# A change to a kernel

A Trainium2 kernel in raw Bass. Each change is traced through the code before it is run; then its result is given, and at the end why.

## The inputs

From the reference program:

~~~python
kernel_name = 'mk_conv_preact_d2_conv_nhwc768_r2_3e757d'
~~~

The reference program's inputs, by name, type and shape:

~~~text
x: float32 [4, 32, 32, 384]
L0_conv_in_proj_w: float32 [384, 384]
L0_conv_conv_w: float32 [192, 1, 3, 3]
L0_conv_conv_b: float32 [192]
L0_conv_x_proj_w: float32 [4, 56, 192]
L0_conv_dt_projs_w: float32 [4, 192, 24]
L0_conv_dt_projs_b: float32 [4, 192]
L0_conv_A_logs: float32 [768, 16]
L0_conv_Ds: float32 [768]
L0_conv_out_norm_g: float32 [192]
L0_conv_out_norm_b: float32 [192]
L0_conv_out_proj_w: float32 [384, 192]
L1_conv_router_w: float32 [4, 384]
L1_conv_router_b: float32 [4]
L1_conv_fc1_w: float32 [4, 96, 384]
L1_conv_fc1_b: float32 [4, 96]
L1_conv_fc2_w: float32 [4, 384, 96]
L1_conv_fc2_b: float32 [4, 384]
~~~

## The kernel

This version passes the check below. Parts that the changes do not touch are left out, as marked.

~~~python
from contextlib import ExitStack
import concourse.bass as bass
from concourse import mybir
F32 = mybir.dt.float32
BF16 = mybir.dt.bfloat16
ALU = mybir.AluOpType
ACT = mybir.ActivationFunctionType
AX_X = mybir.AxisListType.X
P = 128
BATCH = 4
HW = 32
L = HW * HW
C = 384
NC = C // P
DI = 192
HALF = DI - P
N = 16
R = 24
DIRS = 4
KIND = 3
PAIRS = BATCH // 2
TT = L // P
PAD = HW + 2
EXPERTS = 4
HID = 96
BANK = 512
PIECES = 3
PR = 32
UNIT = N
GROUP = 2 * UNIT
GROUPS = PAIRS * 2 * KIND
RING = 4
LAG = 3
LN2 = 0.693147
LOG_MAX = 80.0
def need(eng, semaphore, value):
    if isinstance(value, int) and value <= 0:
        return
    eng.wait_ge(semaphore, value)
def halves():
    return [slice(q * BANK, (q + 1) * BANK) for q in range(L // BANK)]
def head(nc, d):
    with ExitStack() as ctx:
        def sb(name, shape, dt=F32):
            return ctx.enter_context(nc.sbuf_tensor("h_" + name, shape, dt))
        def sem(name):
            return ctx.enter_context(nc.semaphore("h_" + name))
        eye = sb("eye", [P, P])
        win = sb("win", [P, NC, C])
        wx = sb("wx", [P, DIRS * KIND, P])
        gavg = sb("gavg", [P, NC * NC, P])
        conv_p = sb("conv_p", [P, KIND, 10])
        xin = sb("xin", [P, 2, TT, C])
        xt = sb("xt", [P, 2, NC, L])
# ... lines 55 to 73 left out
        big = [ctx.enter_context(nc.psum_tensor(f"h_big{i}", [P, L], F32)) for i in range(2)]
        pz = [ctx.enter_context(nc.psum_tensor(f"h_pz{i}", [P, BANK], F32)) for i in range(2)]
        pst = ctx.enter_context(nc.psum_tensor("h_pst", [P, BANK], F32))
# ... lines 77 to 102 left out
        def xd(pair, k):
            return pair * DIRS + k
        @block.sync
        def _(sp):
            for t, src in ((eye, d["eye"]), (win, d["win"]), (gavg, d["gavg"]), (wx, d["wx"]), (conv_p, d["conv_p"])):
                sp.dma_start(t[:], src).then_inc(weights_in, 16)
            for b in range(BATCH):
                if b >= 2:
                    sp.wait_ge(turned, NC * (b - 1))
                sp.dma_start(xin[:, b % 2], d["x"][b].rearrange("(t p) c -> p t c", p=P)).then_inc(x_in[b], 16)
            for pair in range(PAIRS):
                for b in (2 * pair, 2 * pair + 1):
                    sp.wait_ge(xt_ready, NC * (b + 1))
                    sp.dma_start(d["xt"][b].rearrange("c p l -> p c l"), xt[:, b % 2]).then_inc(xt_out[b], 16)
                sp.wait_ge(z_ready, TT * (pair + 1))
                sp.dma_start(d["sz"][pair], zt[:]).then_inc(z_out, 16)
                sp.wait_ge(xc_ready, KIND * (pair + 1))
                sp.dma_start(d["u"][pair, 0].rearrange("t p l -> p t l"), xc[:]).then_inc(u_out, 16)
                sp.wait_ge(xct_ready, KIND * (pair + 1))
                sp.dma_start(d["u"][pair, 1].rearrange("t p l -> p t l"), xct[:]).then_inc(u_out, 16)
                for k in range(DIRS):
                    i = xd(pair, k)
                    sp.wait_ge(lo_ready, i + 1)
                    for piece, t in enumerate((hi, mid, lo)):
                        for m in range(2):
                            sp.dma_start(d["bc"][pair, k, m, piece * PR:(piece + 1) * PR], t[m * PR:(m + 1) * PR, i % 2])\
                              .then_inc(bc_out[i % 2], 16)
                    sp.dma_start(d["dts"][pair, k], dts[2 * PR:P, i % 2]).then_inc(bc_out[i % 2], 16)
            for b in range(BATCH):
                sp.wait_ge(xt_out[b], 16)
            sp.wait_ge(z_out, 16 * PAIRS)
            sp.wait_ge(u_out, 32 * PAIRS)
            for i in range(2):
                sp.wait_ge(bc_out[i], 16 * 7 * PAIRS * DIRS // 2)
        @block.tensor
        def _(pe):
            pe.wait_ge(weights_in, 16 * 5)
            def transposes(pair):
                for b in (2 * pair, 2 * pair + 1):
                    pe.wait_ge(x_in[b], 16)
                    for c in range(NC):
                        i = b * NC + c
                        if b % 2 == 0 and c < 2:
                            if pair:
                                pe.wait_ge(xpad_ready, KIND * pair)
                        else:
                            pe.wait_ge(xt_ready, i - 1)
                        for t in range(TT):
                            mm = pe.transpose(big[i % 2][:, t * P:(t + 1) * P], xin[:, b % 2, t, c * P:(c + 1) * P], eye[:])
                        mm.then_inc(turned, 1)
            def group_stats(pair):
                for b in (2 * pair, 2 * pair + 1):
                    for step, src in ((0, mv), (1, chan_var)):
                        pe.wait_ge(stats, 2 * b + step + 1)
                        for co in range(NC):
                            for ci in range(NC):
                                rhs = mv[:, b, ci, 0:1] if step == 0 else chan_var[:, b, ci:ci + 1]
                                col = (b * 2 + step) * NC + co
                                mm = pe.matmul(pst[:, col:col + 1], gavg[:, ci * NC + co], rhs,
                                               start=(ci == 0), stop=(ci == NC - 1))
                        mm.then_inc(sums, 1)
            def in_proj(pair):
                pe.wait_ge(xn_ready, 2 * (pair + 1))
                pe.wait_ge(xt_ready, NC * 2 * (pair + 1))
                if pair:
                    pe.wait_ge(rest_ready, DIRS * pair)
                for kind in range(KIND):
                    i = pair * KIND + kind
# ... lines 171 to 214 left out
        def _(act):
            def copy_xt(pair):
                for b in (2 * pair, 2 * pair + 1):
                    for c in range(NC):
                        i = b * NC + c
                        act.wait_ge(turned, i + 1)
                        if b >= 2:
                            act.wait_ge(xt_out[b - 2], 16)
                            act.wait_ge(xn_ready, b - 1)
                        nc.scalar.copy(xt[:, b % 2, c], big[i % 2][:]).then_inc(xt_ready, 1)
            def root(pair):
                for b in (2 * pair, 2 * pair + 1):
                    act.wait_ge(sums, 2 * b + 2)
                    nc.scalar.activation(std[:, b], pst[:, (b * 2 + 1) * NC:(b * 2 + 2) * NC], ACT.Sqrt,
                                         bias=eps[:]).then_inc(std_ready, 1)
            def fill_xpad(pair):
                act.wait_ge(borders, 1)
                for kind in range(KIND):
                    act.wait_ge(xh_done, pair * KIND + kind + 1)
                    need(act, conv_step, pair * KIND * 9)
                    nc.scalar.copy(xpad[:, kind, 1:HW + 1, 1:HW + 1], big[kind % 2][:].rearrange("p (h w) -> p h w", h=HW))\
                      .then_inc(xpad_ready, 1)
            def silu_z(pair):
                for t in range(TT):
                    i = pair * TT + t
                    act.wait_ge(z_done, i + 1)
                    need(act, z_out, 16 * pair)
                    nc.scalar.activation(zt[:, t], pz[i % 2][:, 0:2 * DI], ACT.Silu).then_inc(z_ready, 1)
            def silu_conv(pair):
                for kind in range(KIND):
                    act.wait_ge(conv_step, (pair * KIND + kind + 1) * 9)
                    need(act, u_out, 32 * pair)
                    need(act, xct_ready, KIND * pair)
                    need(act, xd_done, DIRS * pair)
                    nc.scalar.activation(xc[:, kind], acc[:, kind], ACT.Silu, bias=conv_p[:, kind, 9:10]).then_inc(xc_ready, 1)
            def split(pair):
                for k in range(DIRS):
                    i = xd(pair, k)
                    src = big[k % 2]
                    act.wait_ge(xd_done, i + 1)
                    need(act, bc_out[i % 2], 16 * 7 * (i // 2))
                    nc.scalar.copy(dts[2 * PR:P, i % 2], src[2 * PR:P, :])
                    nc.scalar.copy(hi[:, i % 2], src[0:2 * PR, :]).then_inc(hi_ready, 1)
                    act.wait_ge(rest_ready, i + 1)
                    nc.scalar.copy(mid[:, i % 2], rest[:]).then_inc(mid_ready, 1)
            act.wait_ge(weights_in, 16 * 5)
            copy_xt(0)
            root(0)
            fill_xpad(0)
            silu_z(0)
            copy_xt(1)
            silu_conv(0)
            root(1)
            split(0)
            fill_xpad(1)
            silu_z(1)
            silu_conv(1)
            split(1)
        @block.vector
        def _(dve):
            chain = ctx.enter_context(nc.semaphore("h_chain"))
            links = [0]
            def link(ins):
                links[0] += 1
                ins.then_inc(chain, 1)
                dve.wait_ge(chain, links[0])
            link(nc.vector.memset(eps[:], 1e-5))
            def normalise(pair):
                for b in (2 * pair, 2 * pair + 1):
                    for c in range(NC):
                        dve.wait_ge(xt_ready, b * NC + c + 1)
                        for h, q in enumerate(halves()):
                            last = nc.vector.bn_stats(st[:, c, h], xt[:, b % 2, c, q])
                        link(last)
                        last = nc.vector.bn_aggr(mv[:, b, c], st[:, c].rearrange("p a s -> p (a s)"))
                    last.then_inc(stats, 1)
                    dve.wait_ge(stats, 2 * b + 1)
                    dve.wait_ge(sums, 2 * b + 1)
                    link(nc.vector.tensor_copy(gmean[:, b], pst[:, b * 2 * NC:(b * 2 + 1) * NC]))
                    link(nc.vector.tensor_tensor(dev[:, b], mv[:, b, :, 0], gmean[:, b], ALU.subtract))
                    link(nc.vector.tensor_tensor(dev[:, b], dev[:, b], dev[:, b], ALU.mult))
                    nc.vector.tensor_tensor(chan_var[:, b], mv[:, b, :, 1], dev[:, b], ALU.add).then_inc(stats, 1)
                    dve.wait_ge(std_ready, b + 1)
                    link(nc.vector.reciprocal(rstd[:, b], std[:, b]))
                    need(dve, z_done, TT * pair)
                    for c in range(NC):
                        last = nc.vector.tensor_scalar(xn[:, b % 2, c], xt[:, b % 2, c], gmean[:, b, c:c + 1],
                                                       rstd[:, b, c:c + 1], ALU.subtract, ALU.mult)
                    last.then_inc(xn_ready, 1)
            def convolve(pair):
                for kind in range(KIND):
                    dve.wait_ge(xpad_ready, pair * KIND + kind + 1)
                    need(dve, xc_ready, KIND * pair)
                    out = acc[:, kind].rearrange("p (h w) -> p h w", h=HW)
                    for tap in range(9):
                        view = xpad[:, kind, tap // 3:tap // 3 + HW, tap % 3:tap % 3 + HW]
                        w = conv_p[:, kind, tap:tap + 1]
                        at = (pair * KIND + kind) * 9 + tap
                        if tap == 0:
                            nc.vector.tensor_scalar(out, view, w, None, ALU.mult).then_inc(conv_step, 1)
                        else:
                            dve.wait_ge(conv_step, at)
                            nc.vector.scalar_tensor_tensor(out, view, w, out, ALU.mult, ALU.add).then_inc(conv_step, 1)
            def split(pair):
                for k in range(DIRS):
                    i = xd(pair, k)
                    dve.wait_ge(hi_ready, i + 1)
                    need(dve, lo_ready, i)
                    nc.vector.tensor_tensor(rest[:], big[k % 2][0:2 * PR, :], hi[:, i % 2], ALU.subtract).then_inc(rest_ready, 1)
                    dve.wait_ge(mid_ready, i + 1)
                    nc.vector.tensor_tensor(lo[:, i % 2], rest[:], mid[:, i % 2], ALU.subtract).then_inc(lo_ready, 1)
            dve.wait_ge(weights_in, 16 * 5)
            normalise(0)
            convolve(0)
            normalise(1)
            split(0)
            convolve(1)
            split(1)
        @block.gpsimd
        def _(pool):
            nc.gpsimd.memset(xpad[:], 0.0).then_inc(borders, 1)
            for pair in range(PAIRS):
                for kind in range(KIND):
                    pool.wait_ge(xc_ready, pair * KIND + kind + 1)
                    need(pool, u_out, 32 * pair)
                    need(pool, xd_done, DIRS * pair)
                    nc.gpsimd.tensor_copy(xct[:, kind].rearrange("p (w h) -> p h w", w=HW),
                                          xc[:, kind].rearrange("p (h w) -> p h w", h=HW)).then_inc(xct_ready, 1)
def scan(nc, d):
    with ExitStack() as ctx:
        def sb(name, shape, dt=F32):
            return ctx.enter_context(nc.sbuf_tensor("s_" + name, shape, dt))
        def sem(name):
            return ctx.enter_context(nc.semaphore("s_" + name))
        eye = sb("eye", [P, P])
        bc = sb("bc", [PIECES * PR, 2, 2, L], BF16)
        pick = sb("pick", [PIECES * PR, 2, N * P], BF16)
        dtr = sb("dtr", [2 * PR, 2, L])
        wdt = sb("wdt", [2 * PR, 2, P])
        par = sb("par", [P, 2, N + 3])
        u = sb("u", [P, 2, L])
        amin = sb("amin", [P, 2, N])
        aexp = sb("aexp", [P, 2, N])
        aneg = sb("aneg", [P, 2, N])
        dt_ = sb("dt", [P, 2, L])
        dtu = sb("dtu", [P, 2, L])
        ez = sb("ez", [P, L])
        rz = sb("rz", [P, L])
        lz = sb("lz", [P, L])
        qz = sb("qz", [P, L])
        a = sb("a", [P, RING, L])
        h = sb("h", [P, RING, L])
        hc = sb("hc", [P, RING, L])
        crow = sb("crow", [P, RING, L])
        dsum = sb("dsum", [P, 1])
        yout = sb("yout", [P, L])
        pb = ctx.enter_context(nc.psum_tensor("s_pb", [P, 2, L], F32))
        pc = ctx.enter_context(nc.psum_tensor("s_pc", [P, L], F32))
        py = ctx.enter_context(nc.psum_tensor("s_py", [P, L], F32))
        eye_in = sem("eye_in")
        loads = [sem(f"loads{i}") for i in range(2)]
        b_row = sem("b_row")
        c_row = sem("c_row")
        crow_ready = sem("crow_ready")
        a_ready = sem("a_ready")
        b_ready = sem("b_ready")
        h_ready = sem("h_ready")
        hc_ready = sem("hc_ready")
        y_added = sem("y_added")
        y_taken = sem("y_taken")
        y_stored = sem("y_stored")
        z_done = sem("z_done")
        z_taken = sem("z_taken")
        e_ready = sem("e_ready")
        l_ready = sem("l_ready")
        q_ready = sem("q_ready")
        s_ready = sem("s_ready")
        s2_ready = sem("s2_ready")
        s3_ready = sem("s3_ready")
        dt_ready = sem("dt_ready")
        dtu_ready = sem("dtu_ready")
        amin_ready = sem("amin_ready")
        aexp_ready = sem("aexp_ready")
        a_neg_ready = sem("a_neg_ready")
        dsum_ready = sem("dsum_ready")
        block = ctx.enter_context(nc.Block())
        def groups(eng, body):
            body(0, False)
            with eng.Fori(1, GROUPS - 1) as g:
                body(g, False)
            body(GROUPS - 1, True)
        def flow(s):
            return slice(None, None, -1) if s else slice(None)
        @block.sync
        def _(sp):
            sp.dma_start(eye[:], d["eye"]).then_inc(eye_in, 16)
            def load(s, pair, orient, kind):
                k = orient + 2 * s
                for dst, src in (
                    (bc[:, s, 0], d["bc_flat"][bass.ds((pair * DIRS + k) * 2, 1)]),
                    (bc[:, s, 1], d["bc_flat"][bass.ds((pair * DIRS + k) * 2 + 1, 1)]),
                    (pick[:, s], d["pick"][bass.ds(kind, 1)]),
                    (dtr[:, s], d["dts_flat"][bass.ds(pair * DIRS + k, 1)]),
                    (wdt[:, s], d["wdt"][bass.ds(k * KIND + kind, 1)]),
                    (par[:, s], d["par"][bass.ds(k * KIND + kind, 1)]),
                    (u[:, s], d["u_flat"][bass.ds((pair * 2 + orient) * KIND + kind, 1)]),
                ):
                    sp.dma_start(dst, src.rearrange("a p l -> p (a l)")).then_inc(loads[s], 16)
            for s in range(2):
                load(s, 0, 0, 0)
            with sp.Fori(1, GROUPS) as g:
                for s in range(2):
                    sp.wait_ge(h_ready, g * GROUP - GROUP + (s + 1) * UNIT)
                    sp.wait_ge(c_row, g * GROUP - GROUP + (s + 1) * UNIT)
                    if s == 1:
                        sp.wait_ge(y_taken, g)
                        sp.dma_start(d["y_flat"][bass.ds(g - 1, 1)].rearrange("a p l -> p (a l)"), yout[:]).then_inc(y_stored, 16)
                    po = g // KIND
                    load(s, po // 2, po % 2, g % KIND)
            sp.wait_ge(y_taken, GROUPS)
            sp.dma_start(d["y_flat"][bass.ds(GROUPS - 1, 1)].rearrange("a p l -> p (a l)"), yout[:]).then_inc(y_stored, 16)
            sp.wait_ge(y_stored, 16 * GROUPS)
        LOADED = 16 * 7
        @block.tensor
        def _(pe):
            def dt_product(g, s):
                pe.wait_ge(loads[s], (g + 1) * LOADED)
                for q in halves():
                    mm = pe.matmul(pc[:, q], wdt[:, s], dtr[:, s, q], start=True, stop=True)
                mm.then_inc(z_done, 1)
            def add_y(g, j):
                step = g * GROUP + j
                n = j % GROUP
                pe.wait_ge(hc_ready, step + 1)
                if n == 0:
                    need(pe, y_taken, g)
                for q in halves():
                    mm = pe.matmul(py[:, q], eye[:], hc[:, n % RING, q], start=(n == 0), stop=(n == GROUP - 1))
                mm.then_inc(y_added, 1)
            def body(g, last):
                for j in range(GROUP):
                    s, n = j // UNIT, j % UNIT
                    step = g * GROUP + j
                    if n == 0:
                        pe.wait_ge(loads[s], (g + 1) * LOADED)
                    need(pe, h_ready, step - 1)
                    for q in halves():
                        mm = pe.matmul(pb[:, j % 2, q], pick[:, s, n * P:(n + 1) * P], bc[:, s, 0, q], start=True, stop=True)
                    mm.then_inc(b_row, 1)
                    need(pe, crow_ready, step)
                    if n == 5 and not (last and s == 1):
                        pe.wait_ge(z_taken, g * 2 + s + 2)
                    for q in halves():
                        mm = pe.matmul(pc[:, q], pick[:, s, n * P:(n + 1) * P], bc[:, s, 1, q], start=True, stop=True)
                    mm.then_inc(c_row, 1)
                    if n == 4 and not (last and s == 1):
                        pe.wait_ge(crow_ready, step + 1)
                        dt_product(g + s, 1 - s)
                    if j >= LAG or not (isinstance(g, int) and g == 0):
                        add_y(g, j - LAG)
            pe.wait_ge(eye_in, 16)
            dt_product(0, 0)
            pe.wait_ge(z_taken, 1)
            groups(pe, body)
            for j in range(GROUP - LAG, GROUP):
                add_y(GROUPS - 1, j)
        @block.scalar
        def _(act):
            def take_z(g, s, unit):
                act.wait_ge(z_done, unit + 1)
                act.wait_ge(loads[s], (g + 1) * LOADED)
                need(act, dt_ready, unit)
                nc.scalar.activation(ez[:], pc[:], ACT.Abs, bias=par[:, s, N:N + 1]).then_inc(e_ready, 1)
                nc.scalar.activation(rz[:], pc[:], ACT.Relu, bias=par[:, s, N:N + 1]).then_inc(z_taken, 1)
            def exp_z(unit, s):
                act.wait_ge(e_ready, 2 * unit + 1)
                nc.scalar.activation(ez[:], ez[:], ACT.Exp, scale=-1.0).then_inc(e_ready, 1)
                act.wait_ge(amin_ready, unit + 1)
                nc.scalar.activation(aexp[:, s], amin[:, s], ACT.Exp).then_inc(aexp_ready, 1)
            def ln_z(unit):
                act.wait_ge(e_ready, 2 * unit + 2)
                nc.scalar.activation(lz[:], ez[:], ACT.Ln, bias=1.0).then_inc(l_ready, 1)
            def body(g, last):
                for j in range(GROUP):
                    s, n = j // UNIT, j % UNIT
                    step = g * GROUP + j
                    if n == 0:
                        act.wait_ge(dt_ready, g * 2 + s + 1)
                        act.wait_ge(a_neg_ready, g * 2 + s + 1)
                    need(act, h_ready, step - RING + 1)
                    nc.scalar.activation(a[:, j % RING], dt_[:, s], ACT.Exp, scale=aneg[:, s, n:n + 1]).then_inc(a_ready, 1)
                    need(act, hc_ready, step - RING + 1)
                    act.wait_ge(c_row, step + 1)
                    nc.scalar.copy(crow[:, j % RING], pc[:]).then_inc(crow_ready, 1)
                    if last and s == 1:
                        continue
                    if n == 4:
                        take_z(g + s, 1 - s, g * 2 + s + 1)
                    if n == 5 and not (last and s == 1):
                        exp_z(g * 2 + s + 1, 1 - s)
                    if n == 6:
                        ln_z(g * 2 + s + 1)
            act.preload_act_table_set("natural_log_exp_and_others")
            take_z(0, 0, 0)
            exp_z(0, 0)
            ln_z(0)
            groups(act, body)
        @block.vector
        def _(dve):
            def clamp_a(g, s, unit):
                dve.wait_ge(loads[s], (g + 1) * LOADED)
                nc.vector.tensor_scalar(amin[:, s], par[:, s, 0:N], LOG_MAX, None, ALU.min).then_inc(amin_ready, 1)
            def softplus_1(unit):
                dve.wait_ge(e_ready, 2 * unit + 2)
                nc.vector.tensor_scalar(qz[:], ez[:], 1.0, -1.0, ALU.add, ALU.add).then_inc(q_ready, 1)
            def softplus_2(unit, s):
                dve.wait_ge(q_ready, unit + 1)
                dve.wait_ge(l_ready, unit + 1)
                nc.vector.tensor_tensor(qz[:], lz[:], qz[:], ALU.subtract).then_inc(s_ready, 1)
                dve.wait_ge(aexp_ready, unit + 1)
                nc.vector.tensor_scalar(aneg[:, s], aexp[:, s], -1.0, None, ALU.mult).then_inc(a_neg_ready, 1)
            def softplus_3(unit, s):
                dve.wait_ge(s2_ready, unit + 1)
                nc.vector.scalar_tensor_tensor(lz[:], ez[:], LN2, qz[:], ALU.mult, ALU.max).then_inc(s3_ready, 1)
                dve.wait_ge(s3_ready, unit + 1)
                nc.vector.tensor_tensor(dt_[:, s], lz[:], rz[:], ALU.add).then_inc(dt_ready, 1)
            def take_y(g):
                dve.wait_ge(y_added, g * GROUP + GROUP)
                nc.vector.tensor_tensor(dsum[:], par[:, 1, N + 1:N + 2], par[:, 1, N + 2:N + 3], ALU.add).then_inc(dsum_ready, 1)
                dve.wait_ge(dsum_ready, g + 1)
                need(dve, y_stored, g * 16)
                nc.vector.scalar_tensor_tensor(yout[:], u[:, 1], dsum[:], py[:], ALU.mult, ALU.add).then_inc(y_taken, 1)
            def body(g, last):
                for j in range(GROUP):
                    s, n = j // UNIT, j % UNIT
                    step = g * GROUP + j
                    if n == 0:
                        dve.wait_ge(dtu_ready, g * 2 + s + 1)
                    dve.wait_ge(b_row, step + 1)
                    nc.vector.tensor_tensor(pb[:, j % 2], dtu[:, s], pb[:, j % 2], ALU.mult).then_inc(b_ready, 1)
                    dve.wait_ge(b_ready, step + 1)
                    dve.wait_ge(a_ready, step + 1)
                    need(dve, hc_ready, step - RING + 1)
                    f = flow(s)
                    nc.vector.tensor_tensor_scan(h[:, j % RING, f], a[:, j % RING, f], pb[:, j % 2, f], 0.0, ALU.mult, ALU.add)\
                      .then_inc(h_ready, 1)
                    if j == LAG and not (isinstance(g, int) and g == 0):
                        take_y(g - 1)
                    if last and s == 1:
                        continue
                    unit = g * 2 + s + 1
                    if n == 4:
                        clamp_a(g + s, 1 - s, unit)
                    if n == 6:
                        softplus_1(unit)
                    if n == 7:
                        softplus_2(unit, 1 - s)
                    if n == 9:
                        softplus_3(unit, 1 - s)
            clamp_a(0, 0, 0)
            softplus_1(0)
            softplus_2(0, 0)
            softplus_3(0, 0)
            groups(dve, body)
            take_y(GROUPS - 1)
        @block.gpsimd
        def _(pool):
            def add_e(unit):
                pool.wait_ge(s_ready, unit + 1)
                nc.gpsimd.tensor_tensor(qz[:], qz[:], ez[:], ALU.add).then_inc(s2_ready, 1)
            def times_u(unit, s):
                pool.wait_ge(dt_ready, unit + 1)
                nc.gpsimd.tensor_tensor(dtu[:, s], dt_[:, s], u[:, s], ALU.mult).then_inc(dtu_ready, 1)
            def body(g, last):
                for j in range(GROUP):
                    s, n = j // UNIT, j % UNIT
                    step = g * GROUP + j
                    pool.wait_ge(h_ready, step + 1)
                    pool.wait_ge(crow_ready, step + 1)
                    need(pool, y_added, step - RING + 1)
                    nc.gpsimd.tensor_tensor(hc[:, j % RING], h[:, j % RING], crow[:, j % RING], ALU.mult).then_inc(hc_ready, 1)
                    if last and s == 1:
                        continue
                    if n == 7:
                        add_e(g * 2 + s + 1)
                    if n == 9:
                        times_u(g * 2 + s + 1, 1 - s)
            add_e(0)
            times_u(0, 0)
            groups(pool, body)
def tail(nc, d):
    with ExitStack() as ctx:
        def sb(name, shape, dt=F32):
            return ctx.enter_context(nc.sbuf_tensor("t_" + name, shape, dt))
        def sem(name):
            return ctx.enter_context(nc.semaphore("t_" + name))
        eye = sb("eye", [P, P])
        gavg = sb("gavg", [P, NC * NC, P])
        wout = sb("wout", [P, 2, C])
        gam = sb("gam", [P, DI])
        bet = sb("bet", [P, DI])
        wr = sb("wr", [P, NC, EXPERTS])
        rb = sb("rb", [P, EXPERTS])
        w1 = sb("w1", [P, NC, C])
        b1 = sb("b1", [P, NC])
        w2 = sb("w2", [P, NC, C])
        b2 = sb("b2", [EXPERTS, C])
# ... lines 622 to 651 left out
        big = [ctx.enter_context(nc.psum_tensor(f"t_big{i}", [P, L], F32)) for i in range(3)]
        small = [ctx.enter_context(nc.psum_tensor(f"t_small{i}", [P, BANK], F32)) for i in range(2)]
        weights_in = sem("weights_in")
        NW = 12
# ... lines 656 to 687 left out
        def _(sp):
            sp.dma_start(eye[:], d["eye"]).then_inc(weights_in, 16)
            for pair in range(PAIRS):
                need(sp, sum_ready, KIND * pair)
                sp.dma_start(y0[:], d["y_flat"][(pair * 2) * KIND:(pair * 2 + 1) * KIND].rearrange("t p l -> p t l")).then_inc(y_in, 16)
                sp.dma_start(y1[:], d["y_flat"][(pair * 2 + 1) * KIND:(pair * 2 + 2) * KIND].rearrange("t p l -> p t l")).then_inc(y_in, 16)
                need(sp, yln, 4 * pair)
                sp.dma_start(sz[:].rearrange("p t b c -> p t (b c)"), d["sz"][pair]).then_inc(sz_in, 16)
                if pair == 0:
                    for t, src in ((gavg, d["gavg"]), (wout, d["wout"]), (wr, d["wr"]), (w1, d["w1"]), (b1, d["b1"]),
                                   (w2, d["w2"]), (b2, d["b2"]), (spread, d["spread"]),
                                   (gam, d["ln_g"].partition_broadcast(P)), (bet, d["ln_b"].partition_broadcast(P)),
                                   (rb, d["rb"].partition_broadcast(P))):
                        sp.dma_start(t[:], src).then_inc(weights_in, 16)
                for b in (2 * pair, 2 * pair + 1):
                    need(sp, x1_ready, NC * b)
                    sp.dma_start(xt[:], d["xt"][b].rearrange("c p l -> p c l")).then_inc(xt_in, 16)
                    for t in range(TT):
                        i = b * TT + t
                        sp.wait_ge(out_ready, i + 1)
                        sp.dma_start(d["out"][b, t * P:(t + 1) * P, :], out[:, i % 4]).then_inc(out_stored[i % 4], 16)
            for i in range(4):
                sp.wait_ge(out_stored[i], 16 * BATCH * TT // 4)
        @block.tensor
        def _(pe):
            pe.wait_ge(weights_in, 16 * NW)
            for pair in range(PAIRS):
                for t in range(TT):
# ... lines 716 to 720 left out
                    for kind in range(KIND):
                        mm = pe.transpose(small[i % 2][:, kind * P:(kind + 1) * P], yg[:, kind, t * P:(t + 1) * P], eye[:])
                    mm.then_inc(yt_done, 1)
                for kind in range(KIND):
# ... lines 725 to 730 left out
                for b in (2 * pair, 2 * pair + 1):
# ... lines 732 to 740 left out
                    for step in range(2):
                        pe.wait_ge(stats, 2 * b + step + 1)
                        if step == 0:
                            need(pe, out_ready, TT * b)
# ... lines 745 to 796 left out
        def _(act):
            act.wait_ge(weights_in, 16 * NW)
            for pair in range(PAIRS):
                for t in range(TT):
                    i = pair * TT + t
                    act.wait_ge(yt_done, i + 1)
                    need(act, back_done, KIND * pair)
                    src = small[i % 2]
                    nc.scalar.copy(yt[:, t, :, 0:P], src[:, 0:2 * P].rearrange("p (b c) -> p b c", b=2))
                    nc.scalar.copy(yt[:, t, :, P:DI], src[:, 2 * P:3 * P].rearrange("p (b c) -> p b c", b=2)).then_inc(yt_ready, 1)
                act.wait_ge(ln_stat, pair + 1)
                nc.scalar.activation(ln_r[:], ln_mv[:, :, :, 1], ACT.Sqrt, bias=eps[:]).then_inc(ln_std, 1)
                for kind in range(KIND):
                    act.wait_ge(back_done, pair * KIND + kind + 1)
                    nc.scalar.copy(yg[:, kind], big[kind][:]).then_inc(yg_ready, 1)
                for b in (2 * pair, 2 * pair + 1):
                    act.wait_ge(sums, 2 * b + 2)
                    nc.scalar.activation(std[:], small[0][:, NC:2 * NC], ACT.Sqrt, bias=eps[:]).then_inc(std_ready, 1)
                    act.wait_ge(lg_ready, b + 1)
                    nc.scalar.activation(pe_[:], pr[:], ACT.Exp).then_inc(ex_ready, 1)
                    for j in range(NC):
                        if j == 2:
                            act.wait_ge(f1_done, NC * b + 3)
                        else:
                            act.wait_ge(f1_done, NC * b + j + 1)
                        if j == 0:
                            need(act, f2_done, TT * b)
                        nc.scalar.activation(hid[:, j], big[j if j < 2 else 1][:], ACT.Gelu, bias=b1[:, j:j + 1]).then_inc(gelu_ready, 1)
                        if j == 1:
                            act.wait_ge(ct_done, b + 1)
                            nc.scalar.copy(combt[:], big[2][0:EXPERTS, :]).then_inc(ct_ready, 1)
                    for t in range(TT):
                        i = b * TT + t
                        act.wait_ge(f2_done, i + 1)
                        need(act, out_stored[i % 4], 16 * (i // 4))
                        nc.scalar.copy(out[:, i % 4], small[t % 2][:, 0:C]).then_inc(out_ready, 1)
        @block.vector
        def _(dve):
            chain = ctx.enter_context(nc.semaphore("t_chain"))
            links = [0]
            def link(ins):
                links[0] += 1
                ins.then_inc(chain, 1)
                dve.wait_ge(chain, links[0])
            V = nc.vector
            link(V.memset(eps[:], 1e-5))
            for pair in range(PAIRS):
                for kind in range(KIND):
                    dve.wait_ge(y_in, 32 * (pair + 1))
                    need(dve, op_done, 2 * NC * pair)
                    V.tensor_tensor(yg[:, kind].rearrange("p (h w) -> p h w", h=HW), y0[:, kind].rearrange("p (h w) -> p h w", h=HW),
                                    y1[:, kind].rearrange("p (w h) -> p h w", w=HW), ALU.add).then_inc(sum_ready, 1)
                if pair == 0:
                    dve.wait_ge(weights_in, 16 * NW)
                for t in range(TT):
# ... lines 852 to 855 left out
                    for b in range(2):
                        last = V.bn_aggr(ln_mv[:, t, b], ln_st[:, t, b])
                last.then_inc(ln_stat, 1)
                dve.wait_ge(ln_std, pair + 1)
                dve.wait_ge(ln_stat, pair + 1)
                link(V.reciprocal(ln_r[:], ln_r[:]))
                for t in range(TT):
                    for b in range(2):
                        last = V.tensor_scalar(yt[:, t, b], yt[:, t, b], ln_mv[:, t, b, 0:1], ln_r[:, t, b:b + 1], ALU.subtract, ALU.mult)
                last.then_inc(yln, 1)
                dve.wait_ge(yln, 4 * pair + 1)
                flat = yt[:].rearrange("p t b c -> p (t b) c")
                V.tensor_tensor(flat, flat, gam[:].unsqueeze(1).broadcast_to([P, 2 * TT, DI]), ALU.mult).then_inc(yln, 1)
                dve.wait_ge(yln, 4 * pair + 2)
                V.tensor_tensor(flat, flat, bet[:].unsqueeze(1).broadcast_to([P, 2 * TT, DI]), ALU.add).then_inc(yln, 1)
                dve.wait_ge(yln, 4 * pair + 3)
                dve.wait_ge(sz_in, 16 * (pair + 1))
                need(dve, back_done, KIND * pair)
                V.tensor_tensor(gated[:, :, 0:2], yt[:, :, :, 0:P], sz[:, :, :, 0:P], ALU.mult)
                V.tensor_tensor(gated[:, :, 2].rearrange("p t (b c) -> p t b c", b=2), yt[:, :, :, P:DI], sz[:, :, :, P:DI],
                                ALU.mult).then_inc(yln, 1)
                for b in (2 * pair, 2 * pair + 1):
                    dve.wait_ge(xt_in, 16 * (b + 1))
                    need(dve, f2_done, TT * b)
                    for c in range(NC):
                        dve.wait_ge(op_done, NC * b + c + 1)
                        V.tensor_tensor(x1[:, c], xt[:, c], big[c][:], ALU.add).then_inc(x1_ready, 1)
                        dve.wait_ge(x1_ready, NC * b + c + 1)
                        for h, q in enumerate(halves()):
                            last = V.bn_stats(st[:, c, h], x1[:, c, q])
                        link(last)
                        last = V.bn_aggr(mv[:, c], st[:, c].rearrange("p a s -> p (a s)"))
                    last.then_inc(stats, 1)
                    dve.wait_ge(stats, 2 * b + 1)
                    dve.wait_ge(sums, 2 * b + 1)
                    link(V.tensor_copy(gmean[:], small[0][:, 0:NC]))
                    link(V.tensor_tensor(dev[:], mv[:, :, 0], gmean[:], ALU.subtract))
                    link(V.tensor_tensor(dev[:], dev[:], dev[:], ALU.mult))
                    V.tensor_tensor(chan_var[:], mv[:, :, 1], dev[:], ALU.add).then_inc(stats, 1)
                    dve.wait_ge(std_ready, b + 1)
                    link(V.reciprocal(rstd[:], std[:]))
                    for c in range(NC):
                        last = V.tensor_scalar(xn[:, c], x1[:, c], gmean[:, c:c + 1], rstd[:, c:c + 1], ALU.subtract, ALU.mult)
                    last.then_inc(xn_ready, 1)
                    dve.wait_ge(lg_done, b + 1)
                    def wide(x, n=EXPERTS):
                        return x.unsqueeze(2).broadcast_to([P, TT, n])
# ... lines 903 to 921 left out
                    link(V.reciprocal(red[:], red[:]))
                    V.tensor_tensor(comb[:], pr[:], wide(red[:]), ALU.mult).then_inc(comb_ready, 1)
                    for j in range(NC):
                        dve.wait_ge(gelu_ready, NC * b + j + 1)
                        dve.wait_ge(sp_done, NC * b + j + 1)
                        V.tensor_tensor(hid[:, j], hid[:, j], (big[2] if j != 1 else big[0])[:], ALU.mult).then_inc(hw_ready, 1)
def bass_vision_mamba_moe(nc, x, eye, win, wx, gavg, conv_p, pick, wdt, par, wout, ln_g, ln_b, wr, rb, w1, b1, w2, b2, spread, out):
    def scratch(name, shape, dt=F32):
        return nc.dram_tensor("scratch_" + name, shape, dt, kind="Internal").ap()
    bc = scratch("bc", (PAIRS, DIRS, 2, PIECES * PR, L), BF16)
# ... lines 932 to 935 left out
        par=par, wout=wout, ln_g=ln_g, ln_b=ln_b, wr=wr, rb=rb, w1=w1, b1=b1, w2=w2, b2=b2, spread=spread,
        out=out.rearrange("b h w c -> b (h w) c"),
        xt=scratch("xt", (BATCH, NC, P, L)), sz=scratch("sz", (PAIRS, P, TT, 2 * DI)),
        bc=bc, dts=dts, u=u, y_flat=scratch("y", (GROUPS, P, L)),
        bc_flat=bc.rearrange("a k m r l -> (a k m) r l"), dts_flat=dts.rearrange("a k r l -> (a k) r l"),
        u_flat=u.rearrange("a o t p l -> (a o t) p l"),
# ... lines 942 to 952 left out
    def by_kind(w):
        w = np.moveaxis(w, -1, 0)
        return np.stack([w[0:P], w[0:P], np.concatenate([w[P:], w[P:]])])
    wx = np.zeros((DIRS, KIND, P, P), f)
    xw = a["L0_conv_x_proj_w"]
    for kind in range(KIND):
# ... lines 959 to 973 left out
    pick = np.zeros((KIND, PIECES, 2, N, N, P), f)
    for kind in range(KIND):
# ... lines 976 to 980 left out
    wdt = np.zeros((DIRS, KIND, 2 * PR, P), f)
# ... lines 982 to 987 left out
    par = np.zeros((DIRS, KIND, P, N + 3), f)
# ... lines 989 to 1008 left out
_INS = ["x", "eye", "win", "wx", "gavg", "conv_p", "pick", "wdt", "par", "wout", "ln_g", "ln_b", "wr", "rb", "w1", "b1", "w2",
        "b2", "spread"]
def kernel(**inputs):
# ... lines 1012 to 1020 left out
    for name in _INS:
        a = _np.ascontiguousarray(laid[name])
        arrays[f"in_{name}_dram"] = a
        args.append(nc.dram_tensor(f"in_{name}_dram", a.shape, _mybir.dt.from_np(a.dtype), kind="ExternalInput").ap())
    args.append(nc.dram_tensor("out_0_dram", (BATCH, HW, HW, C), F32, kind="ExternalOutput").ap())
# ... lines 1026 to 1029 left out
~~~

## The check

Each version is built for the chip and then run in the instruction-level simulator with its race detector on. The run must end, and the outputs must be finite and agree with the reference within bounds. A version can fail by a data race, a semaphore race, a deadlock, NaN or inf, wrong values, a read of memory that it has not written, or a refusal by the build. The simulator fills memory that was never written with NaN and refuses most reads of bytes that still belong to an earlier tile.

## Change 1, to the kernel above

~~~diff
--- before.py
+++ after.py
@@ -30,7 +30,10 @@
 GROUP = 2 * UNIT
 GROUPS = PAIRS * 2 * KIND
 RING = 4
-LAG = 3
+HC_RING = 8
+LAG = 4
+AHEAD = 2
+PREP = 6
 LN2 = 0.693147
 LOG_MAX = 80.0
 def need(eng, semaphore, value):
@@ -364,7 +367,8 @@
         qz = sb("qz", [P, L])
         a = sb("a", [P, RING, L])
         h = sb("h", [P, RING, L])
-        hc = sb("hc", [P, RING, L])
+        hc = sb("hc", [P, HC_RING, L])
+        du = sb("du", [P, L])
         crow = sb("crow", [P, RING, L])
         dsum = sb("dsum", [P, 1])
         yout = sb("yout", [P, L])
@@ -397,6 +401,7 @@
         aexp_ready = sem("aexp_ready")
         a_neg_ready = sem("a_neg_ready")
         dsum_ready = sem("dsum_ready")
+        skip_ready = sem("skip_ready")
         block = ctx.enter_context(nc.Block())
         def groups(eng, body):
             body(0, False)
@@ -408,29 +413,36 @@
         @block.sync
         def _(sp):
             sp.dma_start(eye[:], d["eye"]).then_inc(eye_in, 16)
-            def load(s, pair, orient, kind):
-                k = orient + 2 * s
+            def load(s, rows):
+                bc_row, kind, dts_row, par_row, u_row = rows
                 for dst, src in (
-                    (bc[:, s, 0], d["bc_flat"][bass.ds((pair * DIRS + k) * 2, 1)]),
-                    (bc[:, s, 1], d["bc_flat"][bass.ds((pair * DIRS + k) * 2 + 1, 1)]),
+                    (bc[:, s, 0], d["bc_flat"][bass.ds(bc_row, 1)]),
+                    (bc[:, s, 1], d["bc_flat"][bass.ds(bc_row + 1, 1)]),
                     (pick[:, s], d["pick"][bass.ds(kind, 1)]),
-                    (dtr[:, s], d["dts_flat"][bass.ds(pair * DIRS + k, 1)]),
-                    (wdt[:, s], d["wdt"][bass.ds(k * KIND + kind, 1)]),
-                    (par[:, s], d["par"][bass.ds(k * KIND + kind, 1)]),
-                    (u[:, s], d["u_flat"][bass.ds((pair * 2 + orient) * KIND + kind, 1)]),
+                    (dtr[:, s], d["dts_flat"][bass.ds(dts_row, 1)]),
+                    (wdt[:, s], d["wdt"][bass.ds(par_row, 1)]),
+                    (par[:, s], d["par"][bass.ds(par_row, 1)]),
+                    (u[:, s], d["u_flat"][bass.ds(u_row, 1)]),
                 ):
                     sp.dma_start(dst, src.rearrange("a p l -> p (a l)")).then_inc(loads[s], 16)
+            def rows_of(g, s):
+                po, kind = g // KIND, g % KIND
+                pair, k = po // 2, po % 2 + 2 * s
+                return (pair * DIRS + k) * 2, kind, pair * DIRS + k, k * KIND + kind, g
             for s in range(2):
-                load(s, 0, 0, 0)
+                load(s, rows_of(0, s))
             with sp.Fori(1, GROUPS) as g:
+                rows = [[sp.snap(v) for v in rows_of(g, s)] for s in range(2)]
+                last_y = sp.snap(g - 1)
+                steps = [sp.snap(g * GROUP - GROUP + (s + 1) * UNIT) for s in range(2)]
                 for s in range(2):
-                    sp.wait_ge(h_ready, g * GROUP - GROUP + (s + 1) * UNIT)
-                    sp.wait_ge(c_row, g * GROUP - GROUP + (s + 1) * UNIT)
+                    sp.wait_ge(h_ready, steps[s])
+                    sp.wait_ge(c_row, steps[s])
                     if s == 1:
-                        sp.wait_ge(y_taken, g)
-                        sp.dma_start(d["y_flat"][bass.ds(g - 1, 1)].rearrange("a p l -> p (a l)"), yout[:]).then_inc(y_stored, 16)
-                    po = g // KIND
-                    load(s, po // 2, po % 2, g % KIND)
+                        sp.wait_ge(skip_ready, g)
+                    load(s, rows[s])
+                sp.wait_ge(y_taken, g)
+                sp.dma_start(d["y_flat"][bass.ds(last_y, 1)].rearrange("a p l -> p (a l)"), yout[:]).then_inc(y_stored, 16)
             sp.wait_ge(y_taken, GROUPS)
             sp.dma_start(d["y_flat"][bass.ds(GROUPS - 1, 1)].rearrange("a p l -> p (a l)"), yout[:]).then_inc(y_stored, 16)
             sp.wait_ge(y_stored, 16 * GROUPS)
@@ -449,32 +461,45 @@
                 if n == 0:
                     need(pe, y_taken, g)
                 for q in halves():
-                    mm = pe.matmul(py[:, q], eye[:], hc[:, n % RING, q], start=(n == 0), stop=(n == GROUP - 1))
+                    mm = pe.matmul(py[:, q], eye[:], hc[:, n % HC_RING, q], start=(n == 0), stop=(n == GROUP - 1))
                 mm.then_inc(y_added, 1)
+            def spread_c(g, j, last=False):
+                step = g * GROUP + j
+                s, n = j // UNIT % 2, j % UNIT
+                if n == 0:
+                    pe.wait_ge(loads[s], (g + 1 + j // GROUP) * LOADED)
+                need(pe, crow_ready, step)
+                if n == PREP + AHEAD + 1 and not (last and s == 1):
+                    pe.wait_ge(z_taken, g * 2 + j // UNIT + 2)
+                for q in halves():
+                    mm = pe.matmul(pc[:, q], pick[:, s, n * P:(n + 1) * P], bc[:, s, 1, q], start=True, stop=True)
+                mm.then_inc(c_row, 1)
             def body(g, last):
+                first = isinstance(g, int) and g == 0
                 for j in range(GROUP):
                     s, n = j // UNIT, j % UNIT
                     step = g * GROUP + j
-                    if n == 0:
-                        pe.wait_ge(loads[s], (g + 1) * LOADED)
                     need(pe, h_ready, step - 1)
                     for q in halves():
                         mm = pe.matmul(pb[:, j % 2, q], pick[:, s, n * P:(n + 1) * P], bc[:, s, 0, q], start=True, stop=True)
                     mm.then_inc(b_row, 1)
-                    need(pe, crow_ready, step)
-                    if n == 5 and not (last and s == 1):
-                        pe.wait_ge(z_taken, g * 2 + s + 2)
-                    for q in halves():
-                        mm = pe.matmul(pc[:, q], pick[:, s, n * P:(n + 1) * P], bc[:, s, 1, q], start=True, stop=True)
-                    mm.then_inc(c_row, 1)
-                    if n == 4 and not (last and s == 1):
-                        pe.wait_ge(crow_ready, step + 1)
+                    if j >= LAG:
+                        add_y(g, j - LAG)
+                    elif not first:
+                        if j < LAG - 1:
+                            add_y(g, j - LAG)
+                        if j == LAG - 2:
+                            add_y(g, -1)
+                    if not (last and j + AHEAD >= GROUP):
+                        spread_c(g, j + AHEAD, last)
+                    if n == PREP and not (last and s == 1):
+                        pe.wait_ge(crow_ready, step + AHEAD + 1)
                         dt_product(g + s, 1 - s)
-                    if j >= LAG or not (isinstance(g, int) and g == 0):
-                        add_y(g, j - LAG)
             pe.wait_ge(eye_in, 16)
             dt_product(0, 0)
             pe.wait_ge(z_taken, 1)
+            for j in range(AHEAD):
+                spread_c(0, j)
             groups(pe, body)
             for j in range(GROUP - LAG, GROUP):
                 add_y(GROUPS - 1, j)
@@ -503,20 +528,26 @@
                         act.wait_ge(a_neg_ready, g * 2 + s + 1)
                     need(act, h_ready, step - RING + 1)
                     nc.scalar.activation(a[:, j % RING], dt_[:, s], ACT.Exp, scale=aneg[:, s, n:n + 1]).then_inc(a_ready, 1)
-                    need(act, hc_ready, step - RING + 1)
-                    act.wait_ge(c_row, step + 1)
-                    nc.scalar.copy(crow[:, j % RING], pc[:]).then_inc(crow_ready, 1)
+                    if not (last and j + AHEAD >= GROUP):
+                        take_c(g, j + AHEAD)
                     if last and s == 1:
                         continue
-                    if n == 4:
+                    if n == PREP:
                         take_z(g + s, 1 - s, g * 2 + s + 1)
-                    if n == 5 and not (last and s == 1):
+                    if n == PREP + 1:
                         exp_z(g * 2 + s + 1, 1 - s)
-                    if n == 6:
+                    if n == PREP + 2:
                         ln_z(g * 2 + s + 1)
+            def take_c(g, j):
+                step = g * GROUP + j
+                need(act, hc_ready, step - RING + 1)
+                act.wait_ge(c_row, step + 1)
+                nc.scalar.copy(crow[:, j % RING], pc[:]).then_inc(crow_ready, 1)
             act.preload_act_table_set("natural_log_exp_and_others")
             take_z(0, 0, 0)
             exp_z(0, 0)
+            for j in range(AHEAD):
+                take_c(0, j)
             ln_z(0)
             groups(act, body)
         @block.vector
@@ -540,16 +571,24 @@
                 nc.vector.tensor_tensor(dt_[:, s], lz[:], rz[:], ALU.add).then_inc(dt_ready, 1)
             def take_y(g):
                 dve.wait_ge(y_added, g * GROUP + GROUP)
+                dve.wait_ge(skip_ready, g + 1)
+                need(dve, y_stored, g * 16)
+                nc.vector.tensor_tensor(yout[:], du[:], py[:], ALU.add).then_inc(y_taken, 1)
+            def skip_part(g):
                 nc.vector.tensor_tensor(dsum[:], par[:, 1, N + 1:N + 2], par[:, 1, N + 2:N + 3], ALU.add).then_inc(dsum_ready, 1)
                 dve.wait_ge(dsum_ready, g + 1)
-                need(dve, y_stored, g * 16)
-                nc.vector.scalar_tensor_tensor(yout[:], u[:, 1], dsum[:], py[:], ALU.mult, ALU.add).then_inc(y_taken, 1)
+                need(dve, y_taken, g)
+                nc.vector.tensor_scalar(du[:], u[:, 1], dsum[:], None, ALU.mult).then_inc(skip_ready, 1)
             def body(g, last):
                 for j in range(GROUP):
                     s, n = j // UNIT, j % UNIT
                     step = g * GROUP + j
                     if n == 0:
                         dve.wait_ge(dtu_ready, g * 2 + s + 1)
+                    if j == LAG and not (isinstance(g, int) and g == 0):
+                        take_y(g - 1)
+                    if j == GROUP - 1:
+                        skip_part(g)
                     dve.wait_ge(b_row, step + 1)
                     nc.vector.tensor_tensor(pb[:, j % 2], dtu[:, s], pb[:, j % 2], ALU.mult).then_inc(b_ready, 1)
                     dve.wait_ge(b_ready, step + 1)
@@ -558,18 +597,16 @@
                     f = flow(s)
                     nc.vector.tensor_tensor_scan(h[:, j % RING, f], a[:, j % RING, f], pb[:, j % 2, f], 0.0, ALU.mult, ALU.add)\
                       .then_inc(h_ready, 1)
-                    if j == LAG and not (isinstance(g, int) and g == 0):
-                        take_y(g - 1)
                     if last and s == 1:
                         continue
                     unit = g * 2 + s + 1
-                    if n == 4:
+                    if n == PREP:
                         clamp_a(g + s, 1 - s, unit)
-                    if n == 6:
+                    if n == PREP + 2:
                         softplus_1(unit)
-                    if n == 7:
+                    if n == PREP + 3:
                         softplus_2(unit, 1 - s)
-                    if n == 9:
+                    if n == PREP + 5:
                         softplus_3(unit, 1 - s)
             clamp_a(0, 0, 0)
             softplus_1(0)
@@ -591,13 +628,13 @@
                     step = g * GROUP + j
                     pool.wait_ge(h_ready, step + 1)
                     pool.wait_ge(crow_ready, step + 1)
-                    need(pool, y_added, step - RING + 1)
-                    nc.gpsimd.tensor_tensor(hc[:, j % RING], h[:, j % RING], crow[:, j % RING], ALU.mult).then_inc(hc_ready, 1)
+                    need(pool, y_added, step - HC_RING + 1)
+                    nc.gpsimd.tensor_tensor(hc[:, j % HC_RING], h[:, j % RING], crow[:, j % RING], ALU.mult).then_inc(hc_ready, 1)
                     if last and s == 1:
                         continue
-                    if n == 7:
+                    if n == PREP + 3:
                         add_e(g * 2 + s + 1)
-                    if n == 9:
+                    if n == PREP + 5:
                         times_u(g * 2 + s + 1, 1 - s)
             add_e(0)
             times_u(0, 0)
~~~

### Trace

1. Hunks in order.
 - Constants: `HC_RING = 8`, `LAG` 3 to 4, `AHEAD = 2`, `PREP = 6`.
 - Buffers: `hc` grows to 8 slots; `du` [P, L] is new.
 - Semaphore `skip_ready` is new.
 - Sync queue: row indices come from `rows_of` and `sp.snap`; the slot 1 load waits for `skip_ready`; the y store moves after both loads.
 - Tensor queue: the C broadcast into `pc` becomes `spread_c`, two steps ahead; `add_y` moves before it; `dt_product` goes to n = 6.
 - Scalar queue: `take_c` runs two steps ahead; the softplus stages shift to `PREP`.
 - Vector queue: `take_y` is split into `skip_part` (j = 31) and an add (j = 4, before the step).
 - Pool queue: `hc` indexing, its `y_added` wait and the stage positions change.

2. Space. Per partition: eye 512, bc, pick, dtr, u, dt, dtu at 8192 each, wdt 1024, par 152, the three small A buffers 384, ez/rz/lz/qz 16384, a, h, crow 16384 each, hc 32768, du and yout 4096 each, dsum 4. The total is about 154 KiB, well below the roughly 208 KiB usable that the Trainium skill gives for SBUF. PSUM is unchanged: `pb` 4 banks, `pc` 2, `py` 2, all eight.

3. Row arithmetic. For g = 7: po = 2, kind = 1, pair = 1, orientation 0. The old u row was (1*2+0)*3+1 = 7, and the new one is g = 7. For s = 1, k = 2, bc row (4+2)*2 = 12, par row 2*3+1 = 7, as before. The snapped values number 13 per trip, taken inside the loop body, so they follow g. How many registers the builder has is not stated in the Trainium skill; nothing printed shows an excess.

4. Does `pc` stay single-owner? The prologue runs `dt_product(0, 0)`, waits `z_taken` 1, then `spread_c(0,0)` and `spread_c(0,1)`. The second needs `crow_ready` 1, which the scalar queue gives in `take_c(0,0)` after `exp_z(0,0)`. That needs only `e_ready`, given by the Abs of `take_z`, and `amin_ready`, given by the initial `clamp_a`. In body j = 6 of group 0, `spread_c(0,8)` is issued, then `crow_ready >= 9` is waited, so step 8 has left `pc`, then `dt_product(0,1)` writes it. Body j = 7 calls `spread_c(0,9)` with n = 9 = PREP+AHEAD+1, waiting `z_taken >= 0+0+2`; the Relu of unit 1 supplies that, behind the Abs on the scalar queue, which the Trainium skill calls strict FIFO. For j = 25 the value is g*2+3, unit g*2+2. In the last group s = 1 both `dt_product` and this wait are skipped. The bank hand-over is closed.

5. Did the removed load wait leave B reads uncovered? The wait in the body at n = 0 is gone. `spread_c` waits at n == 0: prologue for step 0, body j = 14 for slot 1 (`(g+1)*LOADED`), body j = 30 for j = 32, with `(g+1+32//32)*LOADED` = (g+2)*112 on `loads[0]`. Each precedes the B matmul of that half on the same queue. The group g+1 slot 0 load is issued after `h_ready` and `c_row` reach g*32+16, so the j = 30 wait can be met. The last group issues no step 32 or 33.

6. Can loads overwrite live data? Slot 0 is released by `h_ready` (B matmuls consumed) and `c_row` at the 16th step (C matmuls complete, counted in step order, so running ahead changes nothing). Slot 1 also feeds `skip_part`, reading `par[:, 1]` and `u[:, 1]`; `sp.wait_ge(skip_ready, g)` precedes that load, and `skip_ready` follows the `dsum_ready` wait. The first read is covered by the vector `clamp_a(g, 1, ...)` at n = 6, which waits all seven transfers.

7. `crow`, `h`, `a` rings. `take_c(g, j+2)` writes slot (j+2)%4 with `hc_ready >= step-3`, so the pool has finished step-4. For j+2 = 32 the slot is 0, matching since 32 is a multiple of 4. The scan and Exp keep their waits. `hc` slot step%8 waits `y_added >= step-7`, so the reader of step-8 is finished; `add_y` uses n % 8 with n = j % 32, agreeing across groups.

8. Group boundary of `add_y`. For g = 1: j = 0 gives step 28, j = 1 gives 29, j = 2 gives 30 and then 31, j = 3 none, j = 4 gives step 32 with start. No step is lost or repeated, and the trailing loop 28..31 finishes the last group. At j = 4 the tensor queue wants `y_taken >= 1`; `take_y(0)` stands in the vector stream before step 36 and needs `y_added >= 32`, already issued at tensor j = 2. The B matmul at j = 4 needs only `h_ready` 35, steps through 34. Could j = 2 block itself? `add_y` of step 31 wants `hc_ready` 32, whose C copy, B row and scan were issued before. No cycle.

9. Does the look-ahead lock the rings? Scalar body j waits in `take_c` for pool step j-2. That needs scan j-2, whose `a` was issued earlier, and `y_added >= j-9`, issued by tensor body j-6 or sooner. Progress is possible everywhere.

10. Softplus order for unit 1. Scalar: take_z at 6, exp at 7, ln at 8. Vector: clamp after 6, softplus_1 after 8, softplus_2 after 9, softplus_3 after 11. Pool: add_e after 9, times_u after 11. While pool waits for `s_ready`, the vector queue reaches softplus_2 after its own step 9. For vector step 11 `hc_ready` must be through step 7, already issued by pool. The scalar `take_c(13)` needs pool step 9, issued before add_e. The reuse of `ez`, `rz`, `lz` remains behind `need(act, dt_ready, unit)`, and `qz` behind `s3_ready`.

11. `du`, `dsum`, `yout`. `skip_part(g)` writes `dsum` after `take_y(g-1)` waited `skip_ready >= g`, so the previous read is complete. `du` is rewritten after `y_taken >= g`. The add waits `skip_ready >= g+1` and takes one PSUM operand, `py`, which is legal. `yout` waits `y_stored >= g*16`. The store in loop trip g waits `y_taken` g and writes row g-1; that wait, met at vector j = 4, does not hold back the next load, needed only later in the group. `take_y(GROUPS - 1)` meets `skip_ready` 12 from the last j = 31, and the final store waits `y_taken` 12.

12. Left-out lines are outside the scan phase, so they do not decide this change. The riskiest new access is the slot 1 load over `u` and `par` beside the moved skip product, closed by `sp.wait_ge(skip_ready, g)`; next is `pc` reuse at n = 9, closed by the `z_taken` wait. The builder's handling of the snapped indices is the residual risk. The forecast is a pass.

Verdict before the run: it passes the check (chance of passing: 84 in 100).

### Result

The version passed the check.

## Why change 1 passed

A near version deadlocked:

~~~text
DeadlockException: Deadlock detected!
simulate(): machine quiescent with 8 timeline(s) still parked — deadlock:
  Core 0: ACT waits for an instruction of its own.
  The program has branches, so an instruction said to be still to come may never run.
  Core 0: ACT is stuck at I-2245 (Activation, kernel.py:516): s_e_ready (Sem148) is 2 and must be >= 3. ACT I-2245 (Activation, kernel.py:516) would add 1, but ACT is stuck at it; 9 more instructions would add to it.
[cut]
~~~

From that version to this one:

~~~diff
--- before.py
+++ after.py
@@ -535,5 +535,5 @@
                     if n == PREP:
                         take_z(g + s, 1 - s, g * 2 + s + 1)
-                    if n == 5 and not (last and s == 1):
+                    if n == PREP + 1:
                         exp_z(g * 2 + s + 1, 1 - s)
                     if n == PREP + 2:
~~~

The place most easily broken is the order of the softplus stages on the scalar queue once they move to `PREP`. `exp_z` for unit 1 waits `e_ready` at 2 * 1 + 1 = 3. Unit 0 contributes two increments, from its Abs and its first Exp. The third can only come from the Abs in `take_z` for unit 1, issued on the same in-order queue.

In this version `take_z` runs at `n == PREP`, which is 6, and `if n == PREP + 1:` puts `exp_z` at 7, so the Abs stands ahead of the wait. `ln_z` follows at 8, where it needs 4, the value the Exp gives.

The near version kept `if n == 5 and not (last and s == 1):` while `take_z` had moved to 6. Its message fits exactly: `s_e_ready` is 2, must be >= 3, and ACT is stuck at an Activation that would itself add 1. The Abs lies behind the stuck Exp.

The original kernel was protected by `take_z` at `n == 4` and `exp_z` at `n == 5`. The rule comes from the code, with the Trainium skill's strict FIFO for ScalarE and the message agreeing. On a chip the near version would likely hang too; not run.

The trace in hindsight. The forecast was right. Step 10 decided it, with "take_z at 6, exp at 7, ln at 8", which is the order the near version broke; it did not count `e_ready` to 3, and step 12 named the slot 1 load as the riskiest access instead. The counts in steps 3, 5, 8 and 9 recompute as written, among them 13 snapped values, (g+2)*112 on `loads[0]`, `add_y` of 28 to 31 then 32, and `y_added` >= j-9. The pass settles the open doubt of steps 3 and 12 for the builder and simulator: the snapped indices build and give right rows. No step rested on left-out lines.

To carry over. When pipeline stages that wait on each other share one in-order engine queue and are moved to new loop positions, check that each producer is still issued before its consumer's wait, counting the semaphore for the first unit.
